# A change to a kernel

A Trainium2 kernel in raw Bass. Each change is traced through the code before it is run; then its result is given, and at the end why.

## The inputs

From the reference program:

~~~python
kernel_name = 'mk_gnn_preln_d4_gnn_r8_d6eeb2'
~~~

The reference program's inputs, by name, type and shape:

~~~text
x: float32 [1250, 512]
src: int32 [21250]
dst: int32 [21250]
edge_attr_128: float32 [21250, 128]
edge_weight: float32 [21250]
edge_weight1: float32 [21250, 1]
L0_gnn_W_self: float32 [512, 512]
L0_gnn_W_neigh: float32 [512, 512]
L0_gnn_bias: float32 [512]
L0_gnn_gamma: float32 [512]
L0_gnn_beta: float32 [512]
L1_gnn_W1: float32 [512, 256]
L1_gnn_b1: float32 [256]
L1_gnn_W2: float32 [256, 512]
L1_gnn_b2: float32 [512]
L2_gnn_W1: float32 [512, 640]
L2_gnn_b1: float32 [512]
L2_gnn_W2: float32 [512, 512]
L2_gnn_b2: float32 [512]
L2_gnn_W_ih: float32 [1536, 512]
L2_gnn_W_hh: float32 [1536, 512]
L2_gnn_b_ih: float32 [1536]
L2_gnn_b_hh: float32 [1536]
L2_gnn_gamma: float32 [512]
L2_gnn_beta: float32 [512]
L2_gnn_run_mean: float32 [512]
L2_gnn_run_var: float32 [512]
L3_gnn_W: float32 [512, 512]
L3_gnn_b: float32 [512]
~~~

## The kernel

This version passes the check below. Parts that the changes do not touch are left out, as marked.

~~~python
from contextlib import ExitStack
from itertools import islice
import concourse.bass as bass
from concourse import mybir
ACT = mybir.ActivationFunctionType
ALU = mybir.AluOpType
AX = mybir.AxisListType
F32 = mybir.dt.float32
F32R = mybir.dt.float32r
BF16 = mybir.dt.bfloat16
I32 = mybir.dt.int32
N = 1250
E = 21250
D = 512
HID = 256
NB = 10
ROW = 17
TR = 7
TE = TR * ROW
NW = 313
GW = [125, 125, 73]
GN = [125, 125, 63]
LB = 125
LT = 18
LCAP = LT * 128
SE = 125
# ... lines 27 to 32 stand in the diff
    def wait(self, *after):
        for t in after:
            if t is None:
                continue
            if isinstance(t, list):
                self.wait(*t)
                continue
            sem, value = t
            if self.seen.get(sem.name, 0) < value:
                self.seen[sem.name] = value
                self.ops.append(lambda e, sem=sem, value=value: e.wait_ge(sem, value))
    def do(self, fn, *after):
        self.wait(*after)
        self.n += 1
        self.ops.append(lambda e: fn(e).then_inc(self.sem, 1))
        return (self.sem, self.n)
    def quiet(self, fn, *after):
        self.wait(*after)
        self.ops.append(fn)
    def last(self):
        return (self.sem, self.n)
    def flag(self, cell, *after):
        self.wait(*after)
        def fn(e):
            self.reg = e.alloc_register("flag_" + self.sem.name)
            e.reg_load(self.reg, cell)
        self.ops.append(fn)
    def note(self):
        self.n += 1
        self.ops.append(lambda e: e.sem_inc(self.sem, 1))
        return (self.sem, self.n)
    def branch(self, fn):
# ... lines 65 to 67 left out
        self.ops.append(op)
# ... lines 69 to 71 left out
class Slot:
    def __init__(self, sem):
        self.sem, self.n = sem, 0
    def load(self, eng, out, in_, *after):
        eng.wait(*after)
        self.n += 16
        eng.ops.append(lambda e: e.dma_start(out, in_).then_inc(self.sem, 16))
        return (self.sem, self.n)
def rows(b):
    return 128 if b < NB - 1 else N - 128 * (NB - 1)
def got(e, sem, n):
    e.wait_ge(sem, n)
    e.sem_inc(sem, -n)
def chain_ops(e, sem, *fns):
    for fn in fns:
        fn(e).then_inc(sem, 1)
        got(e, sem, 1)
def weave(*gens):
    gens = list(gens)
    while gens:
        for g in list(gens):
            if next(g, gens) is gens:
                gens.remove(g)
def seq(*gens):
    for g in gens:
        yield from g
def gnn(nc, io, out):
    ctx = ExitStack()
    sem = lambda name: ctx.enter_context(nc.semaphore(name))
    BASE = 16512
    def sb(name, shape, dt, off):
        return nc.alloc_sbuf_tensor_at(name, shape, dt, offset=BASE + off)
    slots = {}
    def slot(name):
        if name not in slots:
            slots[name] = Slot(sem("d_" + name))
        return slots[name]
    pe, act, dve, pool, sp = (Engine(sem(n)) for n in ("s_pe", "s_act", "s_dve", "s_pool", "s_sp"))
    off = 0
    def const(name, shape, dt):
        nonlocal off
        size = 2 if dt == BF16 else 4
        for s in shape[1:]:
            size *= s
        t = sb(name, shape, dt, off)
        off += (size + 31) // 32 * 32
# ... lines 118 to 144 left out
    SUM = [const(f"sum{i}", [128, NB], F32) for i in range(2)]
# ... lines 146 to 164 left out
    P_X = 19552
    assert off <= P_X, off
    P_LO = P_X + 20480
    P_HI = P_LO + 51200
    P_Y = P_HI + 51200
# ... lines 170 to 200 left out
    HT = [[sb(f"ht{s}{p}", [128, 4, 128], F32R, P_H + 4096 + 4096 * s + 2048 * p) for p in range(2)] for s in range(2)]
# ... lines 202 to 215 left out
    AG = [[sb(f"ag{c}{p}", [128, 2, (512, 512, 256)[c]], F32R, P_Y + (0, 8192, 16384)[c] + (4096, 4096, 2048)[c] * p) for p in range(2)] for c in range(3)]
# ... lines 217 to 226 left out
    GRAW = sb("graw", [128, 2, 4, 384], F32, P_LO + 20480)
    EAR = [sb(f"ear{i}", [128, 6, 128], F32, P_LO + 40960 + 3072 * i) for i in range(3)]
    EA = [[sb(f"ea{i}{p}", [128, 2, 128], F32R, P_HI + 36864 + 1024 * (2 * i + p)) for p in range(2)] for i in range(4)]
    SH = [sb(f"sh{i}", [128, LB + 1, 6], F32R, (P_W, P_W + 3072, P_HI + 45056)[i]) for i in range(3)]
# ... lines 231 to 236 left out
    TT = [sb(f"tt{p}", [128, 4, 256], F32R, P_LO + 24576 + 4096 * p) for p in range(2)]
    DKS = sb("dks", [65, 1280], F32, P_HI + 20480)
    B2S = sb("b2s", [65, D], F32, P_HI + 25600)
    AGT = [sb("agt0", [128, 4, 1280], F32R, P_Y), sb("agt1", [128, 4, 1280], F32R, P_X)]
    DK = sb("dk", [65, 1280], F32R, P_GAM)
    B2K = sb("b2k", [65, D], F32R, P_WP + 1536)
    IO_S = sb("io_s", [128, LB + 1, 6], BF16, P_WP)
# ... lines 244 to 247 left out
    GW_ = [[sb("gw00", [128, 2, 4, 384], F32R, P_W), sb("gw01", [128, 2, 4, 384], F32R, P_W + 12288)],
# ... lines 249 to 263 left out
    imprecise = dict(allow_small_or_imprecise_dtypes=True)
    pool.do(lambda e: e.iota(TH[:, 0:NW], [[4, NW]], base=0, channel_multiplier=0, **imprecise))
    c_th = pool.do(lambda e: e.iota(TH[:, NW:], [[LB, 10]], base=0, channel_multiplier=0, **imprecise))
    for t in MV:
        pool.do(lambda e, t=t: e.memset(t[:, :, :], 1.0))
    c_nh = pool.do(lambda e: e.memset(NHALF[:, :], -0.5))
    for t in (ONE_B, ONE_F, DR):
        pool.do(lambda e, t=t: e.memset(t[:, :], 1.0))
# ... lines 272 to 279 left out
    c_io = pool.do(lambda e: e.iota(TBASE[:, :], [[LB, 10], [0, LT]], base=62, channel_multiplier=0, **imprecise))
# ... lines 281 to 298 left out
    t_st = [{} for _ in range(5)]
    t_ln = [{} for _ in range(5)]
# ... lines 301 to 309 left out
    def row_starts():
# ... lines 311 to 315 left out
        t_cmp.append(t)
# ... lines 317 to 331 left out
    t_h, t_tr, t_hth, t_htl, t_sg, t_sgm, t_s, t_gh, t_gl = ({} for _ in range(9))
    t_wh = [[None] * 4, [None] * 4]
    t_wl = [[None] * 4, [None] * 4]
    def wsplit(m, k):
        t_wh[m][k] = act.do(lambda e: e.activation(WSN[m][0][:, k, :], WRAW[m][:, k, :], ACT.Copy), l_w[m][k])
        t_wl[m][k] = dve.do(lambda e: e.tensor_tensor(WSN[m][1][:, k, :], WRAW[m][:, k, :], WSN[m][0][:, k, :].bitcast(F32), ALU.subtract), t_wh[m][k])
# ... lines 338 to 350 left out
    def ht_hi(l, b, ps, hi, *after):
        n = rows(b)
        src = ps.rearrange("p (k n) -> p k n", k=4)[:, :, :n]
        t_hth[l, b] = act.do(lambda e: e.activation(hi[:, :, :n], src, ACT.Copy), t_tr[l, b], *after)
    def ht_lo(l, b, ps, hi, lo, *after):
        n = rows(b)
        src = ps.rearrange("p (k n) -> p k n", k=4)[:, :, :n]
        t_htl[l, b] = dve.do(lambda e: e.tensor_tensor(lo[:, :, :n], src, hi[:, :, :n].bitcast(F32), ALU.subtract), t_hth[l, b], *after)
    def sg(b, m):
# ... lines 360 to 362 left out
        for x, (k, p, w) in enumerate(mm):
# ... lines 364 to 371 left out
    def g_hi(b):
        n = rows(b)
        t_gh[b] = act.do(lambda e: e.activation(G[0][:n, b, :], bank(4 + b % 2)[:n, :], ACT.Copy), t_sg[b])
# ... lines 375 to 378 left out
    def g_lo(b):
        n = rows(b)
        t_gl[b] = dve.do(lambda e: e.tensor_tensor(G[1][:n, b, :], bank(4 + b % 2)[:n, :], G[0][:n, b, :].bitcast(F32), ALU.subtract), t_gh[b])
# ... lines 382 to 395 left out
        fn = lambda e, i=i: e.matmul(bank(6)[:1, 8:18], ONE_B[:125, :], CMP[:125, i, NW:], start=(i == 0), stop=(i == NB - 1))
# ... lines 397 to 402 left out
    for g0, g1, n in ((0, 2, 125), (2, 3, GN[2])):
        t_idx = dve.do(lambda e, g0=g0, g1=g1, n=n: e.tensor_scalar(IDX[:n, g0:g1], bank(6)[:n, g0:g1], float(N - TR), 2.0 * ROW, ALU.min, ALU.mult), t_cnt)
# ... lines 405 to 408 left out
    for g in range(3):
        for t, src, lst, name in ((GI, io["ei"], l_gi, "gi"), (GF, io["ef"], l_gf, "gf")):
# ... lines 411 to 413 left out
            pool.ops.append(lambda e, g=g, t=t, src=src, s=s: e.indirect_dma_start(
# ... lines 415 to 419 left out
    for b in range(NB):
        h, r = divmod(b, 5)
        s_mi.n += 32
        def fn(e, b=b, h=h, r=r):
            v = e.value_load(OFFS[0:1, b:b + 1], min_val=0, max_val=E - LCAP)
            for a in range(2):
                e.dma_start(MI[LT * r:LT * (r + 1), h, a, :], io["sd"][a:a + 1, bass.ds(v, LCAP)].rearrange("a (j p) -> (a j) p", p=128)).then_inc(s_mi.sem, 16)
        sp.ops.append(fn)
# ... lines 428 to 432 left out
    def codes(g):
# ... lines 434 to 440 left out
        w = [act.do(lambda e, a=a: e.activation(tw[:n, a, :].rearrange("p (j c) -> p j c", c=ROW), GF[:n, g, :, ROW * a:ROW * (a + 1)], ACT.Copy),
                    l_gf[g], t_ct.get(g - 2), t_codes.get(g - 2)) for a in range(2)]
        a = dve.do(lambda e: e.tensor_scalar(v(dl), dst, WCOL[:n, g:g + 1], -1.5, ALU.subtract, ALU.add), l_gi[g], c_io)
# ... lines 444 to 467 left out
        t_cd.append(f)
        t_codes[g] = [f]
        t_pre[g] = [c, d, w]
    def codes_trans(g):
        n = GN[g]
        oc, rc, tw, ps = TMP[5], TMP[4], TWF[g % 2], bank(6 + g % 2)
        free = [t_cnt, t_offs, t_idx] if g == 0 else ([] if g == 1 else t_codes[0])
        for k, t in enumerate((oc[:n, g, :], rc[:n, g, :], tw[:n, 0, :], tw[:n, 1, :])):
            fn = lambda e, k=k, t=t: e.transpose(ps[:TE, 128 * k:128 * k + n], t, IDENT[:n, :n])
            if k < 3:
                pe.quiet(fn, t_pre[g], c_id, free)
            else:
                t_ct[g] = pe.do(fn)
    def codes_evac(g):
# ... lines 482 to 491 left out
        y = dve.do(lambda e: e.tensor_tensor(WR[:TE, :, :n], wps, WP[:TE, 0:2, cols], ALU.subtract), y)
# ... lines 493 to 495 left out
        y = dve.do(lambda e: e.tensor_tensor(WP[:TE, 4:6, cols], WR[:TE, :, :n], WP[:TE, 2:4, cols], ALU.subtract), y)
        yield
        t_codes[g].append(y)
# ... lines 499 to 511 left out
    def codes2_evac():
# ... lines 513 to 515 left out
        y = dve.do(lambda e: e.tensor_tensor(DLF[:, :], ps[:, 256:436], TBASE[:, :], ALU.subtract), t_c2["t"], c_io)
# ... lines 517 to 536 left out
    def degrees():
        for g in range(3):
            l = slot("degd").load(sp, degd[:, 0:4 * NW].rearrange("m (w l) -> w m l", l=4)[125 * g:125 * g + GN[g]], CDEG[:GN[g], g, :, :], t_cd)
        for m in range(2):
            slot("deg").load(sp, DR[NB * m:NB * m + 9, :], degd[m, 0:1152].rearrange("(b p) -> b p", p=128), l, c_ms)
            t_deg["l"] = slot("deg").load(sp, DR[NB * m + 9:NB * m + 10, 0:N - 1152], degd[m:m + 1, 1152:N])
# ... lines 543 to 546 left out
    def dinv1():
# ... lines 548 to 558 left out
        a = dve.do(lambda e: e.tensor_tensor(DTMP[:, :], DTMP[:, :], DMASK[:, :], ALU.subtract), a)
# ... lines 560 to 574 left out
    def onehots(i, k):
# ... lines 576 to 578 left out
        free = t_build.get(x - 4)
        need = t_codes[min(2, (w0 + nw - 1) // 125)]
        a = dve.do(lambda e: e.tensor_tensor(r[:TE, :, 0, :nw], IO_R[:TE, :, :nw], RC[:TE, sl].unsqueeze(1).to_broadcast([TE, 40, nw]), ALU.is_equal), free, need, c_io)
# ... lines 582 to 622 left out
        for m, (dst, after) in enumerate(((C[i % 2][:, :, :], [t_prw.get(i - 2)]),
                                          (AW[:, i, :, :], [t_sg[NB - 1], t_s[NB - 1], t_ms9] if i > 2 else [t_wl, t_wh]),
                                          (W1S[i % 2][:, :, :], [l_st.get(i - 2), t_cmp, t_cnt]))):
# ... lines 626 to 629 left out
    q_ld, q_oh, q_mm, q_ev, q_cs, q_sum, q_st, q_nx, q_v, q_dr, q_dt, q_ns, q_w, q_fx, q_gi, q_z, q_ts = (
        sem("q_" + n) for n in ("ld", "oh", "mm", "ev", "cs", "sum", "st", "nx", "v", "dr", "dt", "ns", "w", "fx", "gi", "z", "ts"))
# ... lines 632 to 800 left out
    def w1_split():
        l_w1 = slot("w1raw").load(sp, W1RAW[:, :, :], io["L1_W1"].rearrange("(k p) o -> p k o", p=128), t_codes[2], t_c2["c"])
        t_w1.append(act.do(lambda e: e.activation(W1P[0][:, :, :], W1RAW[:, :, :], ACT.Copy), l_w1))
        t_w1.append(pool.do(lambda e: e.tensor_tensor(W1P[1][:, :, :], W1RAW[:, :, :], W1P[0][:, :, :].bitcast(F32), ALU.subtract), t_w1[0]))
# ... lines 805 to 830 left out
    t_pr, t_x1, t_xb, t_self, t_y, t_yh, t_yl, t_sq = ({} for _ in range(8))
# ... lines 832 to 874 left out
    def square(l, j):
        n = rows(j)
        t_sq[l, j] = act.do(lambda e: e.activation(JUNK2[:n, :], X[:n, j, :], ACT.Square, bias=NM[l - 1][:n, j:j + 1], accum_out=SQS[l - 1][:n, j:j + 1]), t_nm[l, j], t_w1, t_sq.get("last"))
        t_sq["last"] = t_sq[l, j]
# ... lines 879 to 903 left out
    def y_prod(j):
        n = rows(j)
        ps = bank(1)[:n, 0:HID]
        hi, lo = HT[j % 2]
        mm = [(k, a, w) for k in range(4) for a, w in ((0, 0), (0, 1), (1, 0))]
        for x, (k, a, w) in enumerate(mm):
# ... lines 910 to 917 left out
    def y_hi(j):
        n = rows(j)
        t_yh[j] = act.do(lambda e: e.activation(Y[0][:n, j, :], bank(1)[:n, 0:HID], ACT.Copy, scale=DINV[:n, j:j + 1]), t_y[j], t_deg["d"])
    def y_lo(j):
        n = rows(j)
        t_yl[j] = dve.do(lambda e: e.scalar_tensor_tensor(Y[1][:n, j, :], bank(1)[:n, 0:HID], DINV[:n, j:j + 1], Y[0][:n, j, :].bitcast(F32), ALU.mult, ALU.subtract), t_yh[j])
        yield
    def lo_part(l, b, ps, hi, lo, *after):
        ht_lo(l, b, ps, hi, lo, *after)
# ... lines 927 to 936 left out
    for s, batches in enumerate(quarters):
# ... lines 938 to 951 left out
        if q == 0 and i >= 2:
            other.append(l0_sum(i - 2))
        if q == 1 and i >= 2:
            other.append(rstd(1, i - 2))
        if q == 1 and i >= 1:
            add_beta(i - 1)
        if q == 2 and i >= 2:
            other.append(l0_norm(i - 2))
        if q == 2 and i >= 3:
            other.append(lo2(i - 3))
        if q == 3 and i >= 2:
            other.append(rstd(2, i - 2))
# ... lines 964 to 966 left out
        if q == 0 and i >= 4:
            other.append(y_lo(i - 4))
# ... lines 969 to 975 left out
    t_p1, t_xf, t_xh, t_xl, t_p2, t_agh, t_agl, t_w2, t_t2, t_ss, t_x2, t_hadd, t_p, t_pb = ({} for _ in range(14))
    built = [t_build[max(t_build)], t_ev[max(t_ev)]]
    EARLY = 7
    def a_hi(d):
        t_ah[d] = act.do(lambda e: e.activation(AHI[:, d, :, :], AW[:, d, :, :], ACT.Copy), t_self[d], t_all[d], t_ms9, t_prw[NB - 2 if d == NB - 2 else NB - 1])
    def a_lo(d, eng):
        t_al[d] = eng.do(lambda e: e.tensor_tensor(ALO[:, d, :, :], AW[:, d, :, :], AHI[:, d, :, :].bitcast(F32), ALU.subtract), t_ah[d])
# ... lines 983 to 985 left out
    def prod1(d, q0, q1):
        n = rows(d)
        ps = bank(2 + d // 2)[:n, HID * (d % 2):HID * (d % 2 + 1)]
        for q, a, w in [(q, 0, w) for q in range(q0, q1) for w in range(2)] + [(q, 1, 0) for q in range(q0, q1)]:
            kk = rows(q)
            first, end = d % 2 == 0 and q == a == w == 0, d % 2 == 1 and q == NB - 1 and a == 1
            fn = lambda e, q=q, a=a, w=w, kk=kk, first=first, end=end: e.matmul(ps, (AHI, ALO)[a][:kk, d, q, :n], Y[w][:kk, q, :], start=first, stop=end)
# ... lines 993 to 997 left out
    def conv1(d):
# ... lines 999 to 1005 left out
        t_xh[d] = act.do(lambda e: e.activation(X1S[0][:n, d, :], XF[i][:n, :], ACT.Copy), t, l_st[8], l_st[9], built)
        t_xl[d] = dve.do(lambda e: e.tensor_tensor(X1S[1][:n, d, :], XF[i][:n, :], X1S[0][:n, d, :].bitcast(F32), ALU.subtract), t_xh[d])
# ... lines 1008 to 1082 left out
    t_pk = dve.do(lambda e: e.tensor_tensor(PK[:, 12:16], PV[:, 28:32], PK[:, 12:16], ALU.subtract), t)
    t_w2p = [act.do(lambda e: e.activation(W2P[0][:, :, :], W2RAW[:, :, :], ACT.Copy), l_w2, t_y[8], t_y[9])]
    t_w2p.append(pool.do(lambda e: e.tensor_tensor(W2P[1][:, :, :], W2RAW[:, :, :], W2P[0][:, :, :].bitcast(F32), ALU.subtract), t_w2p[0]))
# ... lines 1086 to 1092 left out
    def prod2(c, f, q):
# ... lines 1094 to 1096 left out
        for x, (a, w) in enumerate(((0, 0), (1, 0), (0, 1))):
# ... lines 1098 to 1107 left out
    def p2_parts(c):
        hi, lo = AG[c]
        if c < 2:
            return [(f, hi[:, f, :], lo[:, f, :], p2_bank(c, f)) for f in range(2)]
        return [(1, hi[:, :, :], lo[:, :, :], bank(1).rearrange("p (f n) -> p f n", f=2))]
    def p2_hi(c):
        for f, h, _, ps in p2_parts(c):
            t_agh[c, f] = act.do(lambda e, h=h, ps=ps: e.activation(h, ps, ACT.Copy), t_p2[c, f], t_p1[9])
    def p2_lo(c):
        for f, h, l, ps in p2_parts(c):
            t_agl[c, f] = dve.do(lambda e, h=h, l=l, ps=ps: e.tensor_tensor(l, ps, h.bitcast(F32), ALU.subtract), t_agh[c, f], t_p1[9])
            yield
    def w2prod(b):
# ... lines 1121 to 1125 left out
        for x, (f, a, w) in enumerate(mm):
# ... lines 1127 to 1132 left out
            else:
                t_w2[b] = pe.do(fn)
    def conv2(b):
        n = rows(b)
        t2 = T2[b]
        t_t2[b] = dve.do(lambda e: e.scalar_tensor_tensor(t2[:n, :], bank(4 + b % 2)[:n, :], DINV[:n, b:b + 1], B2R[:n, :], ALU.mult, ALU.add),
                         t_w2[b], l_b2, t_x1[9], t_xb[9], t_w2p, p2 if b > 3 else None)
# ... lines 1140 to 1162 left out
    pd = nc.dram_tensor("p_scratch", [N, D], F32).ap()
    xhd = nc.dram_tensor("xh_scratch", [N, D], F32).ap()
    l_pd, l_xh = {}, {}
    def relu3(b):
        n = rows(b)
        norm_relu(3, b, X[:n, b, :], RSTD3[:, b:b + 1], t_ln[3][b], t_x2[b], t_tr.get((3, b - 2)), t_hadd.get(b - 2), t_w2p, [t_x2[x] for x in range(4)], [t_ss[x] for x in range(4)])
        t_hadd[b] = pool.do(lambda e: e.tensor_tensor(X[:n, b, :], X[:n, b, :], H[b % 2][:n, :], ALU.add), t_h[3, b], t_x2[b])
        l_xh[b] = slot("xh").load(sp, xhd[128 * b:128 * b + n, :], X[:n, b, :], t_hadd[b])
    def trans3(b):
        ps = bank(b % 2)
        trans(3, b, ps, t_hth.get((3, b - 2)), t_htl.get((3, b - 2)), t_agl[2, 1] if b % 2 else t_agl[0, 1])
        ht_hi(3, b, ps, HTF[0][:, b], p2)
    def lo3(b):
        ht_lo(3, b, bank(b % 2), HTF[0][:, b], HTF[1][:, b], p2)
        yield
    def p_prod(b):
# ... lines 1179 to 1181 left out
        for x, (k, a, w) in enumerate(mm):
# ... lines 1183 to 1186 left out
        t_p[b] = pe.do(lambda e: e.matmul(ps, ONEK[:, :n], V1K[:, :], start=False, stop=True), t_v1)
        t_pb[b] = act.do(lambda e: e.activation(PB[b % 2][:n, :], ps, ACT.Copy), t_p[b], l_pd.get(b - 2), p2)
# ... lines 1189 to 1194 left out
    t_io = pool.do(lambda e: e.iota(IO_S[:, :, :], [[1, LB + 1], [0, 6]], base=-62, channel_multiplier=0, **imprecise), t_build[max(t_build)], t_oh[max(t_oh)])
# ... lines 1196 to 1203 left out
    p2 = []
# ... lines 1205 to 1218 left out
    p2.extend([t_p2[0, 1], t_p2[1, 1], t_p2[2, 1]])
# ... lines 1220 to 1223 left out
    def va_split(k):
        t_va[0].append(act.do(lambda e: e.activation(VA[0][:, k, :], VARAW[:, k, :], ACT.Copy), l_va, p2))
        t_va[1].append(pool.do(lambda e: e.tensor_tensor(VA[1][:, k, :], VARAW[:, k, :], VA[0][:, k, :].bitcast(F32), ALU.subtract), t_va[0][k]))
# ... lines 1227 to 1230 left out
    t_v1 = t_v1 + [act.do(lambda e: e.activation(V1K[:, :], V1S[:, :], ACT.Copy), l_v1, p2)]
    t_v1.append(dve.do(lambda e: e.tensor_tensor(V1K[32:33, :], V1S[32:33, :], V1K[32:33, :].bitcast(F32), ALU.subtract), t_v1[-1]))
    t_vb = [act.do(lambda e: e.activation(VB[0][:, :], VBRAW[:, :], ACT.Copy), l_vb, p2)]
    t_vb.append(pool.do(lambda e: e.tensor_tensor(VB[1][:, :], VBRAW[:, :], VB[0][:, :].bitcast(F32), ALU.subtract), t_vb[0]))
# ... lines 1235 to 1237 left out
    for p in range(2):
        t_pad = pool.do(lambda e, p=p: e.memset(HTF[p][:, NB - 1, :, N - 1152:].bitcast(F32), 0.0), p2)
    l_v2 = slot("v2raw").load(sp, V2RAW[:, :, :], io["L2_W2T"].rearrange("(k p) o -> p k o", p=128), t_va)
    for r in (0, 32, 64):
        l_k = [slot("dks").load(sp, DKS[r:r + 1, :N], degd[0:1, 0:N], p2),
               slot("b2s").load(sp, B2S[r:r + 1, :], io["L2_b2"].rearrange("(a n) -> a n", a=1), p2)]
    t_k, t_v2 = [], [[], []]
    def k_rows():
        t = pool.do(lambda e: e.memset(DK[:, :].bitcast(F32), 0.0), t_x2[0], t_x2[1], t_xf[9])
        yield
        for r in (0, 32, 64):
            a = dve.do(lambda e, r=r: e.tensor_copy(DK[r:r + 1, :N], DKS[r:r + 1, :N]), l_k, t)
# ... lines 1250 to 1252 left out
        t_k.append(dve.do(lambda e: e.tensor_tensor(DK[64:65, :N], DKS[64:65, :N], DK[64:65, :N].bitcast(F32), ALU.subtract), a))
        yield
        t_k.append(dve.do(lambda e: e.tensor_tensor(B2K[32:33, :], B2S[32:33, :], B2K[32:33, :].bitcast(F32), ALU.subtract), b))
        yield
    def v2_split(k):
        t_v2[0].append(act.do(lambda e: e.activation(V2[0][:, k, :], V2RAW[:, k, :], ACT.Copy), l_v2, t_k))
        t_v2[1].append(pool.do(lambda e: e.tensor_tensor(V2[1][:, k, :], V2RAW[:, k, :], V2[0][:, k, :].bitcast(F32), ALU.subtract), t_v2[0][k]))
    NU = NB * LT // 2
    UB = LT // 2
    t_ea, t_eal, t_z, t_zp, t_zh, t_zl, t_sc, t_s2, t_ts, t_tt, t_tth, t_ttl, t_ag, t_agth, t_agtl = ({} for _ in range(15))
    l_ea, l_zp = {}, {}
    def load_ea(c):
        b, i = divmod(6 * c, LT)
        s = slot(f"ear{c % 3}")
        sp.wait([t_eal.get(3 * (c - 3) + i) for i in range(3)], p2)
        s.n += 16
        def fn(e):
            v = e.value_load(OFFS[0:1, b:b + 1], min_val=0, max_val=E - LCAP)
            if i:
                v = v + 128 * i
# ... lines 1273 to 1289 stand in the diff
    def gather(u):
        i, before = zslot(u)
        s = slot(f"zp{i}")
        pool.wait(t_zl.get(before), l_pd[8], l_pd[9], t_c2["c"])
        op = dict(compute_op=ALU.add) if added(u) else {}
        if added(u):
            pool.wait(t_zp[u])
        for h in range(2):
            s.n += 16
            pool.ops.append(lambda e, h=h: e.indirect_dma_start(
                ZP[i][:, h, :], None, pd, bass.IndirectOffsetOnAxis(ap=SIDX[:, 2 * u + h:2 * u + h + 1], axis=0), **op).then_inc(s.sem, 16))
        l_zp[u] = (s.sem, s.n)
    def scatter_rows(g):
        t_s2[g] = dve.do(lambda e: e.tensor_tensor(SH[g % 3][:, :, :], IO_S[:, :, :], SDL[:, 6 * g:6 * g + 6].unsqueeze(1).to_broadcast([128, LB + 1, 6]), ALU.is_equal),
                         t_io, t_c2["c"], [t_sc.get(3 * (g - 3) + i) for i in range(3)], [t_x2[x] for x in (4, 5, 6)], p2)
        yield
    def zbank(u):
        return bank(2 * (u % 2), 2)
    def z_prod(u):
        for h in range(2):
            ps = bank(2 * (u % 2) + h)
            for x, (a, w) in enumerate(((0, 0), (0, 1), (1, 0))):
                fn = lambda e, a=a, w=w, x=x, h=h, ps=ps: e.matmul(ps, EA[u % 4][a][:, h, :], VB[w][:, :], start=(x == 0), stop=(x == 2))
                pe.wait((t_eal if a else t_ea)[u], t_vb, t_zp.get(u - 2), t_hth[3, 8], t_htl[3, 8], t_hth[3, 9], t_htl[3, 9], t_agl[1, 0], t_agl[1, 1])
                if (h, x) == (1, 2):
                    t_z[u] = pe.do(fn)
                else:
                    pe.quiet(fn)
    def z_add(u):
        z = ZP[zslot(u)[0]][:, :, :].rearrange("p h n -> p (h n)")
        if added(u):
            t_zp[u] = act.do(lambda e: e.activation(z, zbank(u), ACT.Copy), t_z[u], t_zl.get(zslot(u)[1]), t_tr[3, 8], t_tr[3, 9], t_hadd[8], t_hadd[9], t_vb, t_v1, t_ss[9])
        else:
            t_zp[u] = dve.do(lambda e: e.tensor_tensor(z, zbank(u), z, ALU.add), t_z[u], l_zp[u])
    def z_hi(k):
        u = order[k]
        t_zh[u] = act.do(lambda e: e.activation(ZSH[k % 3][:, :, :], ZP[zslot(u)[0]][:, :, :], ACT.Relu), t_zp[u], l_zp[u], t_sc.get(before(k, 3)), t_v2)
    def z_lo(k):
        u = order[k]
        t_zl[u] = dve.do(lambda e: e.scalar_tensor_tensor(ZSL[k % 2][:, :, :], ZP[zslot(u)[0]][:, :, :], 0.0, ZSH[k % 3][:, :, :].bitcast(F32), ALU.max, ALU.subtract),
                         t_zh[u], t_sc.get(before(k, 2)), t_p[9])
    def scatter(k):
        u = order[k]
        b = u // UB
        mates = [x for x in order if x // UB == b]
        ps = bank(4 + b % 2)[:LB, :]
        for h in range(2):
            t = 2 * u + h
            for p in range(2):
                z = (ZSH[k % 3], ZSL[k % 2])[p]
                first, end = u == mates[0] and h == p == 0, u == mates[-1] and h == p == 1
                fn = lambda e, h=h, t=t, z=z, first=first, end=end: e.matmul(ps, SH[t // 6 % 3][:, :LB, t % 6], z[:, h, :], start=first, stop=end)
                pe.wait(t_s2[t // 6], t_zh[u], t_zl[u] if p else None)
                if first:
                    pe.wait(t_tth.get(b - 2), t_ttl.get(b - 2), t_t2[8], t_t2[9])
                if h == p == 1:
                    t_sc[u] = pe.do(fn)
                else:
# ... lines 1348 to 1354 stand in the diff
        return bank(4 + b % 2).rearrange("p (k n) -> p k n", k=4)[:, :, :LB]
    def t_trans(b):
        ps = bank(4 + b % 2)
        for k in range(4):
            fn = lambda e, k=k: e.transpose(ps[:, 128 * k:128 * k + LB], TS[b % 2][:LB, 128 * k:128 * (k + 1)], IDENT[:LB, :LB])
            if k < 3:
                pe.quiet(fn, t_ts[b], l_tf[b])
            else:
                t_tt[b] = pe.do(fn)
    def tt_hi(b):
        hi = TT[0][:, :, LB * (b % 2):LB * (b % 2 + 1)]
        t_tth[b] = act.do(lambda e: e.activation(hi, tview(b), ACT.Copy), t_tt[b], t_ag.get(b // 2 - 1), t_tpad)
    def tt_lo(b):
        hi, lo = (TT[p][:, :, LB * (b % 2):LB * (b % 2 + 1)] for p in range(2))
        t_ttl[b] = dve.do(lambda e: e.tensor_tensor(lo, tview(b), hi.bitcast(F32), ALU.subtract), t_tth[b], t_ag.get(b // 2 - 1))
        yield
    def agg(j, m):
        ps = bank(6 + m // 2)[:, 256 * (m % 2):256 * (m % 2 + 1)]
        pe.quiet(lambda e: e.matmul(ps, B2K[:, 128 * m:128 * (m + 1)], DK[:, 2 * LB * j:2 * LB * j + 256], start=True, stop=False),
                 t_k, t_agth.get(j - 1), t_agtl.get(j - 1), t_pb[8], t_pb[9])
        mm = [(k, a, w) for k in range(4) for a, w in ((0, 0), (1, 0), (0, 1))]
        for x, (k, a, w) in enumerate(mm):
            fn = lambda e, k=k, a=a, w=w, x=x: e.matmul(ps, V2[w][:, k, 128 * m:128 * (m + 1)], TT[a][:, k, :], start=False, stop=(x == 11))
            pe.wait(*((t_ttl if a else t_tth)[2 * j + i] for i in range(2)), t_v2)
            if (m, x) == (3, 11):
                t_ag[j] = pe.do(fn)
            else:
                pe.quiet(fn)
    def agg_hi(j):
        src = bank(6, 2).rearrange("p (m n) -> p m n", m=4)[:, :, :2 * LB]
        dst = AGT[0][:, :, 2 * LB * j:2 * LB * (j + 1)]
        t_agth[j] = act.do(lambda e: e.activation(dst, src, ACT.Copy), t_ag[j], t_apad)
    def agg_lo(j):
        src = bank(6, 2).rearrange("p (m n) -> p m n", m=4)[:, :, :2 * LB]
        dst, hi = (AGT[p][:, :, 2 * LB * j:2 * LB * (j + 1)] for p in (1, 0))
        t_agtl[j] = dve.do(lambda e: e.tensor_tensor(dst, src, hi.bitcast(F32), ALU.subtract), t_agth[j], t_apad)
        yield
    t_gate, t_gwh, t_gwl, t_gr, t_gz, t_tn, t_gn, t_hh, t_gd, t_gt, t_x3 = ({} for _ in range(11))
    l_gw = {}
    def load_gw(m):
        if m:
            l_gw[m] = [slot("graw").load(sp, GRAW[:, :, :, :], io["L2_Wg"][m], t_gwl[m - 1], t_ag[NB // 2 - 1])]
        else:
            l_gw[0] = [slot(f"graw{i}").load(sp, GR0[i][:, :], io["L2_Wg"][0, :, i // 4, i % 4, :],
                                             [t_eal[NU - 9 + 3 * (i // 2) + x] for x in range(3)] if i < 6 else [t_p[9], t_vb, t_t2[9]]) for i in range(8)]
    def gw_split(m):
        hi, lo = GW_[m % 2]
        after = [t_gate[m - 2, 2, 3]] if m > 1 else [t_ag[NB // 2 - 1], t_z[NU - 1]] if m else [t_zl[NU - 1], t_zl[NU - 2], t_zl[NU - 3], t_sc[NU - 4], t_sc[NU - 5], t_sc[NU - 6]]
        t_gwh[m], t_gwl[m] = [], []
        for i in range(8):
            raw = GRAW[:, i // 4, i % 4, :] if m else GR0[i][:, :]
            h, l = hi[:, i // 4, i % 4, :], lo[:, i // 4, i % 4, :]
            t_gwh[m].append(act.do(lambda e, raw=raw, h=h: e.activation(h, raw, ACT.Copy), l_gw[m][i] if m == 0 else l_gw[m], after))
            eng = pool if m else dve
            t_gwl[m].append(eng.do(lambda e, raw=raw, h=h, l=l: e.tensor_tensor(l, raw, h.bitcast(F32), ALU.subtract), t_gwh[m][i], after))
    def gates(m, c):
        b0, nb = CH[c]
        n = 128 * nb
        i = (3 * m + c) % 2
        need = (2, 4, 4)[c]
        for x, (g, mats) in enumerate(((0, (1, 0)), (2, (1,)), (2, (0,)), (1, (1, 0)))):
            ps = bank(4 * i + x)[:, :n]
            mm = [(mat, k, a, w) for mat in mats for k in range(4) for a, w in ((0, 0), (1, 0), (0, 1))]
            for y, (mat, k, a, w) in enumerate(mm):
                rhs = HTF[a][:, b0:b0 + nb, k, :] if mat else AGT[a][:, k, 128 * b0:128 * b0 + n]
                fn = lambda e, ps=ps, mat=mat, k=k, w=w, g=g, rhs=rhs, y=y, e2=len(mm) - 1: e.matmul(
                    ps, GW_[m % 2][w][:, mat, k, 128 * g:128 * (g + 1)], rhs, start=(y == 0), stop=(y == e2))
                pe.wait((t_gwl if w else t_gwh)[m][4 * mat + k])
                if y == 0:
                    pe.wait(t_pad, free_gate(m, c, x))
                if not mat:
                    pe.wait([t_agth[j] for j in range(need + 1)], [t_agtl[j] for j in range(need + 1)], t_apad)
                if y < len(mm) - 1:
                    pe.quiet(fn)
                else:
                    t_gate[m, c, x] = pe.do(fn)
            yield
# ... lines 1432 to 1434 left out
    def free_gate(m, c, x):
        q = prev(m, c, 2)
        if q is not None:
            return [t_x3[q]] if x == 0 else [t_tn[q]] if x in (1, 2) else [t_gz[q]]
        if c == 0:
            return [t_zp[NU - 1], t_zp[NU - 2]]
        return [t_tth[NB - 1], t_ttl[NB - 1], t_tth[NB - 2], t_ttl[NB - 2], t_pv, t_agth[NB // 2 - 1], t_agtl[NB // 2 - 1]]
    def gru(m, c):
# ... lines 1443 to 1447 left out
        after = [t_gd[q], t_gt[q]] if q else [t_sc[NU - 1], t_z[NU - 1], t_v2, t_gwh[0], t_gwl[0]]
# ... lines 1449 to 1456 left out
        t = dve.do(lambda e: e.tensor_tensor(DD, HH, T, ALU.subtract), t_gn[m, c], t_hh[m, c], after)
# ... lines 1458 to 1486 left out
    UO = sb("uo", [SE, 5, LB], F32, P_H + 3072)
    UT = sb("ut", [LB, D], F32, P_H + 6144)
# ... lines 1489 to 1511 left out
    def general2_pe(e):
        def spread(start, stop):
            got(e, q_oh, 1)
            for j in range(5):
                t = e.matmul(bank(j)[:LB, :], UO[:, j, :], UP[:, :], start=start, stop=stop)
# ... lines 1517 to 1527 left out
    def general2_dve(e):
        for ticket in [t_hth[3, 8], t_htl[3, 8], t_hth[3, 9], t_htl[3, 9], t_agl[1, 0], t_agl[1, 1], t_t2[8], t_t2[9], l_pd[8], l_pd[9],
                       t_io, t_tr[3, 8], t_tr[3, 9], t_hadd[8], t_hadd[9], t_w2[9], *t_vb]:
            e.wait_ge(*ticket)
        chain_ops(e, q_v, lambda e: e.memset(SDL[:, :], 2000.0), lambda e: e.memset(UP[:, :], 0.0))
        for g in range(2):
            e.memset(UO[:, :, :], 0.0).then_inc(q_oh, 1)
            with e.Fori(0, SN):
                got(e, q_z, 1)
                chain_ops(
# ... lines 1538 to 1540 left out
                    lambda e: e.tensor_scalar(UF[:, 0:1], UI[:, 1:2], float(62 + 5 * LB * g), None, ALU.subtract),
                    *(lambda e, j=j: e.tensor_scalar(UO[:, j, :], IO_S[:SE, :LB, 0], float(LB * j), UF[:, 0:1], ALU.add, ALU.is_equal) for j in range(4)))
                e.tensor_scalar(UO[:, 4, :], IO_S[:SE, :LB, 0], float(4 * LB), UF[:, 0:1], ALU.add, ALU.is_equal).then_inc(q_oh, 1)
            got(e, q_ev, 1)
            e.memset(UO[:, :, :], 0.0).then_inc(q_oh, 1)
            for j in range(5):
                got(e, q_ev, 1)
                chain_ops(e, q_v, lambda e: e.tensor_copy(UT[:, :], bank(j)[:LB, :]))
                e.sem_inc(q_st, 1)
            got(e, q_nx, 1)
        e.sem_inc(q_w, 3)
    for c in range(3):
        load_ea(c)
    chain_3 = seq(l1_add(1), norms(2), l1_add(2))
    side = seq(k_rows())
    for b in range(NB):
        if b + 1 < NB:
            trans3(b + 1)
        if b + 2 < NB:
            relu3(b + 2)
        if b in (5, 6):
# ... lines 1562 to 1573 stand in the diff
    def fix_t(b):
        sp.wait(t_ts[b])
        def fix(e):
            e.dma_start(TS[b % 2][:LB, :], tsd[b]).then_inc(q_ts, 16)
# ... lines 1578 to 1649 stand in the diff
    l_a1, l_out = {}, {}
    t_w3 = [[], []]
    def w3_split():
        l_w3 = slot("w3raw").load(sp, W3RAW[:, :, :], io["L3_WT"].rearrange("(k p) o -> p k o", p=128), t_gwh[3], t_gwl[3])
        for k in range(4):
            t_w3[0].append(act.do(lambda e, k=k: e.activation(W3[0][:, k, :], W3RAW[:, k, :], ACT.Copy), l_w3, t_gate[2, 2, 3]))
            t_w3[1].append(pool.do(lambda e, k=k: e.tensor_tensor(W3[1][:, k, :], W3RAW[:, k, :], W3[0][:, k, :].bitcast(F32), ALU.subtract), t_w3[0][k], t_gate[2, 2, 3]))
    def load_a1(b):
        l_a1[b] = slot(f"a1r{b % 2}").load(sp, A1R[b % 2][:, :, :rows(b)], aw1d[b].rearrange("p (q d) -> p q d", q=NB)[:, :, :rows(b)],
                                           t_a1h.get(b - 2), t_a1l.get(b - 2), l_st[8], l_st[9], t_gate[3, 2, 3])
    def a1_split(b):
        n = rows(b)
        t_a1h[b] = act.do(lambda e: e.activation(A1[b % 2][0][:, :, :n], A1R[b % 2][:, :, :n], ACT.Copy), l_a1[b], t_o.get(b - 2), t_gate[3, 2, 3])
        t_a1l[b] = pool.do(lambda e: e.tensor_tensor(A1[b % 2][1][:, :, :n], A1R[b % 2][:, :, :n], A1[b % 2][0][:, :, :n].bitcast(F32), ALU.subtract), t_a1h[b], t_o.get(b - 2))
    def stat3(*blocks):
        for b in blocks:
            yield from lnstat(4, b, X3[:rows(b), b, :], t_x3[3, b // 4])
# ... lines 1667 to 1680 left out
    def h3_trans(b):
        ps = bank(1 + b % 2)
        trans(4, b, ps, t_hth.get((4, b - 2)), t_htl.get((4, b - 2)), t_tn[3, 1])
        hi, lo = HT3[b % 3]
        ht_hi(4, b, ps, hi, t_g3.get(b - 3), t_w3, t_gate[2, 2, 3])
        ht_lo(4, b, ps, hi, lo, t_g3.get(b - 3))
    def g3_prod(b):
# ... lines 1688 to 1690 left out
        for x, (k, a, w) in enumerate(mm):
# ... lines 1692 to 1700 left out
        t_g3h[b] = act.do(lambda e: e.activation(G3[0][:n, b, :], ps, ACT.Copy), t_g3[b], t_gate[3, c, 3], t_hh[3, c])
        t_g3l[b] = dve.do(lambda e: e.tensor_tensor(G3[1][:n, b, :], ps, G3[0][:n, b, :].bitcast(F32), ALU.subtract), t_g3h[b])
    def o_prod(b):
# ... lines 1704 to 1706 left out
        for x, (q, a, w) in enumerate(mm):
# ... lines 1708 to 1721 left out
    for s3 in range(12):
        m, c = divmod(s3, 3)
        if s3:
            for x, _ in enumerate(gates(m, c)):
# ... lines 1726 to 1730 left out
        if c == 1 and m < 3:
            gw_split(m + 1)
            if m < 2:
                load_gw(m + 2)
# ... lines 1735 to 1771 left out
    with nc.Block() as block:
        @block.tensor
        def _(e):
            pe.run(e)
        @block.vector
        def _(e):
            dve.run(e)
        @block.scalar
        def _(e):
            act.run(e)
        @block.gpsimd
        def _(e):
            pool.run(e)
        @block.sync
        def _(e):
            sp.run(e)
def kernel(**i):
# ... lines 1789 to 1808 left out
    io = {n: nc.dram_tensor(n, a.shape, mybir.dt.from_np(a.dtype), kind="ExternalInput").ap() for n, a in arrays.items()}
    out = nc.dram_tensor("out", (N, D), F32, kind="ExternalOutput").ap()
# ... lines 1811 to 1813 left out
~~~

## The check

Each version is built for the chip and then run in the instruction-level simulator with its race detector on. The run must end, and the outputs must be finite and agree with the reference within bounds. A version can fail by a data race, a semaphore race, a deadlock, NaN or inf, wrong values, a read of memory that it has not written, or a refusal by the build. The simulator fills memory that was never written with NaN and refuses most reads of bytes that still belong to an earlier tile.

## Change 1, to the kernel above

~~~diff
--- before.py
+++ after.py
@@ -27,6 +27,11 @@
 SN = E // SE
 FIRST = 4
 META = 14
+ZN = 3
+ADDED = [u for u in range(82) if u % 2 == 1]
+LO_POOL = [u for u in range(90) if u % 2 == 0]
+AT = {"ea_hi": (-2.9, -2.9), "ea_lo": (-2.8, -2.8), "z": (0, 0), "add": (.1, .1), "gather": (-4, 0), "hi": (.5, 4.6), "lo": (1.6, 5.7), "sc": (3.3, 7.4), "rows": .3}
+FIRST_GATES = (4, 6, 8, 11)
 class Engine:
     def __init__(self, sem):
         self.sem, self.n, self.ops, self.seen = sem, 0, [], {}
@@ -1273,17 +1278,22 @@
             e.dma_start(EAR[c % 3][:, :, :].rearrange("p t n -> p (t n)"), io["eaT"][:, bass.ds(v, 768)]).then_inc(s.sem, 16)
         sp.ops.append(fn)
         l_ea[c] = (s.sem, s.n)
-    def ea_split(u):
-        raw = EAR[u // 3 % 3][:, 2 * (u % 3):2 * (u % 3) + 2, :]
+    def ea_raw(u):
+        return EAR[u // 3 % 3][:, 2 * (u % 3):2 * (u % 3) + 2, :]
+    def ea_hi(u):
+        t_ea[u] = act.do(lambda e: e.activation(EA[u % 4][0][:, :, :], ea_raw(u), ACT.Copy), l_ea[u // 3], t_z.get(u - 4), p2)
+    def ea_lo(u):
         hi, lo = EA[u % 4]
-        t_ea[u] = act.do(lambda e: e.activation(hi[:, :, :], raw, ACT.Copy), l_ea[u // 3], t_z.get(u - 4), p2)
-        t_eal[u] = (dve if added(u) else pool).do(lambda e: e.tensor_tensor(lo[:, :, :], raw, hi[:, :, :].bitcast(F32), ALU.subtract), t_ea[u])
+        t_eal[u] = (pool if u in LO_POOL else dve).do(lambda e: e.tensor_tensor(lo[:, :, :], ea_raw(u), hi[:, :, :].bitcast(F32), ALU.subtract), t_ea[u], t_z.get(u - 4))
+        c = u // 3 + 3
+        if u % 3 == 2 and c < NU // 3:
+            load_ea(c)
     def added(u):
-        return u % 2 == 1 and u < NU - 8
+        return u in ADDED
     slot_of, last_in = {}, {}
     def zslot(u):
         if u not in slot_of:
-            i = 3 * added(u) + sum(added(x) == added(u) for x in range(u)) % 3
+            i = (ZN if added(u) else 0) + sum(added(x) == added(u) for x in range(u)) % (6 - ZN if added(u) else ZN)
             slot_of[u] = (i, last_in.get(i))
             last_in[i] = u
         return slot_of[u]
@@ -1348,7 +1358,6 @@
                     pe.quiet(fn)
         if u == mates[-1]:
             t_scb[b] = t_sc[u]
-        return u == mates[-1]
     def t_out(b):
         t_ts[b] = act.do(lambda e: e.activation(TS[b % 2][:LB, :], bank(4 + b % 2)[:LB, :], ACT.Copy), t_scb[b], t_tt.get(b - 2), t_p[9])
     def tview(b):
@@ -1562,12 +1571,10 @@
             for k in (2 * b - 10, 2 * b - 9):
                 v2_split(k)
         if b > 6:
-            ea_split(b - 7)
+            ea_hi(b - 7)
+            ea_lo(b - 7)
         p_prod(b)
         weave(seq(*([lo3(b + 1)] if b + 1 < NB else [])), islice(chain_3, 8 if b < 2 else 4), islice(side, 3 if b > 1 else 0))
-        if b > 6:
-            weave(scatter_rows(b - 7))
-    load_ea(3)
     for eng, part in ((sp, general2_sp), (pool, general2_pool), (pe, general2_pe), (dve, general2_dve)):
         eng.branch(part)
     l_tf = {}
@@ -1578,72 +1585,67 @@
             e.wait_ge(q_ts, 16 * (b + 1))
         sp.branch(fix)
         l_tf[b] = sp.note()
-    AHEAD, LAG = 4, 3
-    turn = {u: u + AHEAD * added(u) for u in range(NU)}
-    order = sorted(range(NU), key=lambda u: (turn[u], u))
+    due = lambda name, u: u + AT[name][added(u)]
+    order = sorted(range(NU), key=lambda u: due("hi", u))
     t_scb = {}
+    events = []
+    def at(t, fn, *args):
+        events.append((t, len(events), fn, args))
     def before(k, n):
         return order[k - n] if k >= n else None
-    ahead = [u for u in range(NU) if not added(u)]
-    for u in range(3):
-        gather(ahead.pop(0))
-    for p, t in ((0, t_w2[9]), (1, l_xh[9])):
-        t_apad = pool.do(lambda e, p=p: e.memset(AGT[p][:, :, N:].bitcast(F32), 0.0), t, t_hadd[9])
-    for p in range(2):
-        t_tpad = pool.do(lambda e, p=p: e.memset(TT[p][:, :, 2 * LB:].bitcast(F32), 0.0), t_p[9])
-    k, rows_made, later = 0, 3, {}
-    def consume(k):
-        nonlocal rows_made
-        at = lambda x, *fns: later.setdefault(k + x, []).extend(fns)
-        for fn in later.pop(k, []):
-            fn()
-        v = k - LAG
-        if 0 <= v < NU and scatter(v):
-            b = order[v] // UB
-            at(1, lambda: t_out(b), lambda: fix_t(b))
-            at(3, lambda: t_trans(b))
-            at(4, lambda: tt_hi(b))
-            at(5, lambda: weave(tt_lo(b)))
-            if b % 2:
-                for m in range(4):
-                    at(6 + m, lambda m=m: agg(b // 2, m))
-                at(10, lambda: agg_hi(b // 2))
-                at(11, lambda: weave(agg_lo(b // 2)))
-        if k < NU:
-            z_hi(k)
-        if 0 <= k - 1 < NU:
-            z_lo(k - 1)
-        if rows_made < NU // 3 and all(3 * (rows_made - 3) + i in t_sc for i in range(3)):
-            weave(scatter_rows(rows_made))
-            rows_made += 1
+    def run_gen(gen, *args):
+        weave(gen(*args))
     for u in range(NU):
-        z_prod(u)
-        z_add(u)
-        if u + 3 < NU:
-            ea_split(u + 3)
-            if (u + 3) % 3 == 2 and (u + 3) // 3 + 3 < NU // 3:
-                load_ea((u + 3) // 3 + 3)
+        if u > 2:
+            at(due("ea_hi", u), ea_hi, u)
+            at(due("ea_lo", u), ea_lo, u)
+        at(due("z", u), z_prod, u)
+        _, last = zslot(u)
+        free = due("lo", last) if last is not None else -99
         if added(u):
-            gather(u)
-        while k < NU and turn[order[k]] <= u:
-            consume(k)
-            k += 1
-        while ahead and ahead[0] <= u + 4 and zslot(ahead[0])[1] in t_zl:
-            gather(ahead.pop(0))
-    load_gw(0)
-    while k <= NU + 2:
-        consume(k)
-        k += 1
-        if k == NU + 1:
-            gw_split(0)
+            at(max(due("add", u), free), z_add, u)
+            at(max(due("add", u), free), gather, u)
+        else:
+            at(max(due("gather", u), free), gather, u)
+            at(due("add", u), z_add, u)
+        k = order.index(u)
+        at(due("hi", u), z_hi, k)
+        at(due("lo", u), z_lo, k)
+        at(due("sc", u), scatter, k)
+    for g in range(NU // 3):
+        if g < 3:
+            run_gen(scatter_rows, g)
+        else:
+            at(max(due("sc", 3 * (g - 3) + i) for i in range(3)) + AT["rows"], run_gen, scatter_rows, g)
+    for b in range(NB):
+        t = max(due("sc", u) for u in range(UB * b, UB * (b + 1)))
+        at(t + 1, t_out, b)
+        at(t + 1, fix_t, b)
+        at(t + 2.5, t_trans, b)
+        at(t + 3, tt_hi, b)
+        at(t + 4, run_gen, tt_lo, b)
+        if b % 2:
+            for m in range(4):
+                at(t + 5 + m, agg, b // 2, m)
+            at(t + 9, agg_hi, b // 2)
+            at(t + 10, run_gen, agg_lo, b // 2)
+    t = due("lo", NU - 1)
+    at(t - 3, load_gw, 0)
+    at(t + .5, gw_split, 0)
+    for x, d in enumerate(FIRST_GATES):
+        at(t + d, lambda: next(first))
+    first = gates(0, 0)
+    def pads():
+        for p, t in ((0, t_w2[9]), (1, l_xh[9])):
+            t_apad.append(pool.do(lambda e, p=p: e.memset(AGT[p][:, :, N:].bitcast(F32), 0.0), t, t_hadd[9]))
+        for p in range(2):
+            t_tpad.append(pool.do(lambda e, p=p: e.memset(TT[p][:, :, 2 * LB:].bitcast(F32), 0.0), t_p[9]))
+    t_apad, t_tpad = [], []
+    at(3.5, pads)
+    for _, _, fn, args in sorted(events, key=lambda x: x[:2]):
+        fn(*args)
     for b in range(NB):
         l_x3 = slot("x3").load(sp, X3[:rows(b), b, :], xhd[128 * b:128 * b + rows(b), :], t_z[NU - 1], t_zl[NU - 1], t_sc[NU - 1], (slot("xh").sem, slot("xh").n))
-    first = gates(0, 0)
-    while later:
-        if k in (NU + 5, NU + 7, NU + 9, NU + 12):
-            next(first)
-        consume(k)
-        k += 1
     weave(first)
     load_gw(1)
     t_g3, t_g3h, t_g3l, t_a1h, t_a1l, t_o, t_xo, t_xb3 = ({} for _ in range(8))
~~~

### Trace

1. Hunks in order.
 - Constants: `ZN`, `ADDED`, `LO_POOL`, the time table `AT`, and `FIRST_GATES`.
 - `ea_split` becomes `ea_hi` (ACT) and `ea_lo` (DVE or Pool) on the EA and EAR buffers. `load_ea` moves into `ea_lo`. `added` and `zslot` are rewritten over the ZP slots.
 - `scatter` loses its return value.
 - The b loop calls `ea_hi`/`ea_lo`. Its `scatter_rows` call and the `load_ea(3)` call after the loop go.
 - The `consume` loop becomes a time-sorted event list. It touches ZSH, ZSL, ZP, SH, TS, TT, AGT, banks 0-7 and the tickets `t_sc`, `t_zl`, `t_zp`, `t_ag`. `t_apad` and `t_tpad` become lists.

2. Membership. NU = 90 and UB = 9. The old `added` was odd u below 82, and `ADDED` is the same set. `(6 - ZN if added(u) else ZN)` gives 3 and 3, so the slots are unchanged. `LO_POOL` holds the evens, so only 83, 85, 87 and 89 move from Pool to DVE. A `tensor_tensor` from SBUF to SBUF is legal there. No fault here.

3. EA buffers. Is EA[u%4] free when written? `ea_hi` runs at u-2.9 with `t_z.get(u - 4)`, and z_prod(u-4) is emitted at u-4, so the ticket exists. `ea_lo` at u-2.8 has `t_ea[u]` and the same ticket. For EAR, `load_ea(c)` is emitted right after `ea_lo` of unit 3(c-3)+2 and waits the three `t_eal`. `load_ea(3)` is emitted by `ea_lo(2)` at b = 9, before `ea_hi(9)` at 6.1. This closes.

4. ZP slots. A non-added u gathers at max(u-4, free). With last = u-6, free = u-6+1.6 = u-4.4, so `t_zl.get(before)` exists. Near the end, 85 follows 82: free = 83.6, and z_lo for 82 is also at 83.6 but was appended earlier, so it sorts first. z_add(85) at 85.1 then finds `l_zp[85]`. An added u has free = u-6+5.7 = u-.3, below u+.1. This closes.

5. SH rows. `scatter_rows(g)` for g ≥ 3 is placed .3 after the latest scatter of units 3(g-3)..+2, so all three `t_sc` exist. The latest such time is 3g-7+7.4+.3 = 3g+.7, before the first user at 3g+3.3. This closes.

6. Emission order of hi, lo and scatter. Each unit has hi time H, lo at H+1.1 and scatter at H+2.8, since 1.6-.5 = 5.7-4.6 = 1.1 and 3.3-.5 = 7.4-4.6 = 2.8. All three lists therefore follow `order`. First trips: 0 (.5), 2 (2.5), 4 (4.5), 1 (5.6), 6 (6.5), 3 (7.6), 8 (8.5), 5 (9.6).

7. Question: does `t_sc.get(before(k, 3))` in `z_hi` find its ticket at emission? `get` returns None for a scatter not yet emitted, and `wait` skips None. The requirement is H(k-3)+2.8 < H(k).
 - k = 3: scatter of 0 at 3.3, hi at 5.6, holds.
 - k = 5: scatter of 4 at 7.3, hi at 7.6, holds.
 - k = 6: scatter of 1 at 8.4, hi at 8.5, holds.
 - k = 7: scatter of 6 at 9.3, hi at 9.6, holds.
 - In the steady part the gaps alternate .9 and 1.1, so three steps span 2.9 or 3.1. It holds.

8. The same question for the tail, where odd units from 83 are not added. Hi times: 80 at 80.5, 77 at 81.6, 82 at 82.5, 83 at 83.5, 79 at 83.6, 84 at 84.5, 85 at 85.5, 81 at 85.6, 86 at 86.5. For unit 79, three back in `order` is 77, and 83.6-81.6 = 2.0, less than 2.8. Scatter of 77 is emitted at 77+7.4 = 84.4, after z_hi of 79 at 83.6. So `t_sc.get(77)` is None and the wait vanishes. Both use the same buffer: `ZSH[k % 3]` is written by ACT for 79 and read by the PE for 77.

9. Could another wait order the pair? z_hi of 79 has `t_zp[79]`, `l_zp[79]` and `t_v2`. Tickets are produced at emission, and every ACT wait up to 83.6 names an increment emitted by then. The PE matmuls of scatter 77 come later on PE's list, after z_prod(84) at 84, so nothing ACT waits for can include them. In the other direction, scatter waits `t_s2[t // 6], t_zh[u]` and `t_zl[u]` of 77 only. Neither direction is ordered, and the Trainium skill's architecture overview says engines run in parallel unless a semaphore stands between them. ACT may overwrite the ZSH copy of 77 before or during its matmuls.

10. z_lo needs H(k)-H(k-2) > 1.7. In the steady part this is 2.0. For 79 it is 83.6-82.5 = 1.1: lo at 84.7 against scatter of 82 at 85.3, so `t_sc.get(before(k, 2))` is None for `ZSL[k % 2]`. Unit 84 fails as well: hi at 84.5 is before scatter of 82 at 85.3, and lo at 85.6 is before scatter of 83 at 86.3. The fault repeats over several tail units. The old `consume` called `scatter(v)` with v = k-3 before `z_hi(k)`, which kept the ticket present; that property went with the removed loop.

11. Remaining places.
 - Banks 4/5: scatter of block b+2 begins at 9b+21.3 for even b, after tt_lo(b) at 9b+18.4. For odd b the times are 9b+22.3 and 9b+19.4. The tickets exist.
 - TT: agg m=3 of an odd b is at 9b+23.4, before tt_hi(b+1) at 9b+26.4.
 - `load_gw(0)` at 87.6 reads `t_eal` up to 89, made at 86.2. `gw_split(0)` at 91.1 reads `t_zl[89]` (90.6) and `t_sc[86]` (89.3).
 - `first` is bound before the events run. Pads at 3.5 precede every tt_hi.
 - No wait cycle appears: PE's scatter of 77 waits only on tickets already emitted on ACT and DVE.

12. Weighing. The lost waits are definite in the emitted program and independent of timing. The first is ACT's ZSH write for unit 79 against the PE read for unit 77. Damaged sums could follow, but the race detector should meet the unordered pair first. The forecast is a data race.

Verdict before the run: it fails with a data race (chance of passing: 4 in 100).

### Result

The version failed with a data race.

~~~text
RaceCondition: Single-core race (core 0)
WRITE(zsh1_230) without proper synchronization with prior op READ(zsh1_230) which is PE instruction #3376, but this WRITE is only synchronized with PE instructions through #3356.
Prior Instruction I-4576 :  PE Matmult wait:S[s_act]>=516 out=[dt.float32@PS_set+2048:[[4096, 125], [1, 512]]] in=[dt.float32r@zsh1_230_set:[[1024, 128], [1, 512]], dt.float32r@sh1_221_set+4:[[756, 128], [6, 125]]] start_tensor_calc=False stop_tensor_calc=False tile_size=(128, 128) tile_position=(0, 0) 
Current Instruction I-9785 : ACT Activation wait:S[d_zp3]>=448 out=[dt.float32r@zsh1_230_set:[[1024, 128], [1, 1024]]] in=[dt.float32@zp3_226_set:[[1024, 128], [1, 1024]], 0, 1, 0] func=ActivationFunctionType.Relu  update:S[s_act]++1
~~~

## Trying a fix

Step 8 found this fault. `zsh1` is `ZSH[82 % 3]`; the WRITE's `S[d_zp3]>=448` is the fourteenth 32-count gather of slot 3, unit 79. The unguarded READ, PE #3376, belongs to the scatter of unit 77; ordering reaches only #3356. Step 10's `ZSL` cases need the same cure.

~~~diff
--- before.py
+++ after.py
@@ -1586,6 +1586,9 @@
         sp.branch(fix)
         l_tf[b] = sp.note()
-    due = lambda name, u: u + AT[name][added(u)]
+    pushed = {}
+    due = lambda name, u: u + AT[name][added(u)] + (pushed.get(u, 0) if name in ("hi", "lo", "sc") else 0)
     order = sorted(range(NU), key=lambda u: due("hi", u))
+    for k, u in enumerate(order):
+        pushed[u] = max([0] + [due(a, order[k - n]) + .05 - due(b, u) for a, b, n in (("hi", "hi", 1), ("sc", "hi", 3), ("sc", "lo", 2)) if k >= n])
     t_scb = {}
     events = []
@@ -1608,5 +1611,5 @@
         else:
             at(max(due("gather", u), free), gather, u)
-            at(due("add", u), z_add, u)
+            at(max(due("add", u), free), z_add, u)
         k = order.index(u)
         at(due("hi", u), z_hi, k)
~~~

Each `hi` now follows the scatter three back and each `lo` the one two back, so both `get` calls find tickets. Only tail units move: 79 to 84.45, 89 to 91.05. `z_lo` of 86 moves to 89.3, past unit 89's add at 89.1, hence the second edit. Rows, `t_out` and `gw_split` follow the moved times; `t_sc[86]` at 91.0 precedes 92.65. A hidden fault in left-out lines remains the main risk. Chance of passing: 86 in 100.

The patched version passed the check.

The run confirms that the two edits together pass; neither was tested alone, and the patched version was not run on a chip. The patch cures the fault: the tail lookups in `z_hi` and `z_lo` find real tickets again. It keeps the event list and gives up some early emission of tail units, with the blocks and gate work timed from them. The other `.get` lookups still drop a missing ticket silently, so another change to `AT` needs the same check.

## Why change 1 failed

The rule that decides the case is in the code: `get` yields `None` for a reader not yet emitted, and `wait` skips `None`. Before the change, `consume` called `scatter(v)` with v = k - 3 ahead of `z_hi(k)`, which kept both lookups filled. A chip could be harmed too: ACT may overwrite rows that PE still needs, as the engines run in parallel (step 9).

The trace in hindsight. The forecast was right. Steps 8 and 9 decided it and hold. Step 10 named more losses: the `ZSL` ticket for unit 79, and both tickets for unit 84. No run reported those. The patched version removes them by holding `hi` behind the scatter three back and `lo` behind the scatter two back. The result settles the doubt whether some indirect wait covered the `ZSH` reuse: it did not. The verdict did not rest on left-out lines.

To carry over. When a schedule is rebuilt from time offsets and waits look up tickets with `.get` at emission, check that every reused buffer's reader is emitted before its next writer. Check above all where the membership pattern changes near the end, since steady-state spacing can hide a lost wait.
